# A change to a kernel

A Trainium2 kernel in raw Bass. Each change is traced through the code before it is run; then its result is given, and at the end why.

## The inputs

From the reference program:

~~~python
kernel_name = 'mk_adj_preln_d2_adj_128_8f1b4a'
~~~

The reference program's inputs, by name, type and shape:

~~~text
x: float32 [16, 1024, 128]
adj: float32 [1024, 1024]
L0_gnn_weight: float32 [128, 128]
L0_gnn_bias: float32 [128]
L1_gnn_w3_w: float32 [128, 256]
L1_gnn_w3_b: float32 [128]
L1_gnn_u3_w: float32 [128, 128]
L1_gnn_u3_b: float32 [128]
L1_gnn_w4_w: float32 [128, 256]
L1_gnn_w4_b: float32 [128]
L1_gnn_w5_w: float32 [128, 256]
L1_gnn_w5_b: float32 [128]
L1_gnn_u5_w: float32 [128, 128]
L1_gnn_u5_b: float32 [128]
~~~

## The kernel

This version passes the check below. Parts that the changes do not touch are left out, as marked.

~~~python
import concourse.bass as bass
from concourse import mybir
from contextlib import ExitStack
def gnn_kernel(nc, x, adj, w0, b0, w3, b3, u3, c3, w4, b4, w5, b5, u5, c5, out):
    F32 = mybir.dt.float32
    F32R = mybir.dt.float32r
    F16 = mybir.dt.float16
    I32 = mybir.dt.int32
    ACT = mybir.ActivationFunctionType
    ALU = mybir.AluOpType
    BATCHES, NODES, D = x.shape
    P = 128
    BLOCKS = NODES // P
    HALF = NODES // 2
    HB = BLOCKS // 2
    PAIRS = BATCHES // 2
    STEPS = 5
    HRS = 2 + 2 * STEPS
    LAST = HRS - 1
    QS = 2 * STEPS
# ... lines 21 to 30 stand in the diff
    x_dram = x.rearrange("n (p b) d -> n p (b d)", b=BLOCKS)
# ... lines 32 to 34 left out
    with ctx:
        def sb(name, shape, dt=F32):
            return ctx.enter_context(nc.sbuf_tensor(name, shape, dt))
# ... lines 38 to 41 left out
        def sem(name):
            return ctx.enter_context(nc.semaphore(name))
        adj_hi = sb("adj_hi", [P, BLOCKS, NODES], F16)
        adj_lo = sb("adj_lo", [P, BLOCKS, NODES], F16)
# ... lines 46 to 67 stand in the diff
        x_in = two("x_in", [P, BLOCKS, D])
        x1 = two("x1", [P, BLOCKS, D])
        y = two("y", [P, BLOCKS, D])
# ... lines 71 to 75 left out
        h16_hi = two("h16_hi", [P, NODES], F16)
        h16_lo = two("h16_lo", [P, NODES], F16)
# ... lines 78 to 81 left out
        rstd = two("rstd", [P, BLOCKS])
# ... lines 83 to 91 stand in the diff
        rh_lo = sb("rh_lo", [P, NODES], F16)
        cand = sb("cand", [P, NODES])
        w_in = cand[:, 0:6 * D].rearrange("p (k d) -> p k d", d=D)
        ps_m = [bank("ps_m0"), bank("ps_m1")]
        ps_v = [bank("ps_v0"), bank("ps_v1")]
# ... lines 97 to 113 stand in the diff
        bias_done = sem("bias_done")
        adjT_done = sem("adjT_done")
        adj_hi_done = sem("adj_hi_done")
        adj_lo_done = sem("adj_lo_done")
        x_loaded = [sem(f"x_loaded{s}") for s in range(2)]
        stored = [sem(f"stored{s}") for s in range(2)]
        turn_asked = sem("turn_asked")
        turned_hi = [sem(f"turned_hi{k}") for k in range(2)]
        turned_lo = [sem(f"turned_lo{k}") for k in range(2)]
        big_done = sem("big_done")
        h_done = sem("h_done")
        end_done = sem("end_done")
        hu_done = sem("hu_done")
# ... lines 127 to 131 left out
        m_hi_done = sem("m_hi_done")
        h16_hi_done = sem("h16_hi_done")
        nh_hi_done = sem("nh_hi_done")
        hu_copied = sem("hu_copied")
        r_ready = sem("r_ready")
        z_ready = sem("z_ready")
# ... lines 138 to 144 stand in the diff
        m_lo_done = sem("m_lo_done")
        h16_lo_done = sem("h16_lo_done")
        nh_lo_done = sem("nh_lo_done")
        r_sum = sem("r_sum")
# ... lines 149 to 163 left out
        def cols(half):
            return slice(half * HALF, (half + 1) * HALF)
        def blks(half):
            return slice(half * HB, (half + 1) * HB)
        def flat(t, half):
            return t[:, blks(half), :].rearrange("p b d -> p (b d)")
# ... lines 170 to 186 left out
        def before_all(p):
            return type(p) is int and p == 0
# ... lines 189 to 192 left out
        def n_steps(p, j, i):
            return QS * p + (max(j - 2, 0) + 2 * i)
# ... lines 195 to 200 left out
        def moments(e, p, layer, slot):
            n, op = n_stats(p, layer, slot), moment_op[layer]
            c = MOMENT_OPS * n
            st, v, t, r, g = stats[slot], var_eps[slot], newton[slot], rstd[slot], gap[slot]
            def wait_apart(done):
                e.wait_ge(op, c + done)
                if e is nc.gpsimd:
                    e.sem_inc(moment_asked, 1)
            e.wait_ge(stats_done[layer], n + 1)
            e.tensor_tensor(mean[slot][:, :], st[:, :, 1], st[:, :, 4], op=ALU.add)
            e.tensor_tensor(g[:, :], st[:, :, 1], st[:, :, 4], op=ALU.subtract)
            e.tensor_tensor(v[:, :], st[:, :, 2], st[:, :, 5], op=ALU.add).then_inc(op, 1)
            e.wait_ge(op, c + 1)
            e.tensor_tensor(g[:, :], g[:, :], g[:, :], op=ALU.mult)
            e.tensor_scalar(mean[slot][:, :], mean[slot][:, :], -0.5, None, ALU.mult)
            e.tensor_scalar(v[:, :], v[:, :], 1.0 / D, EPS, ALU.mult, ALU.add).then_inc(op, 1)
            wait_apart(2)
            e.tensor_scalar(g[:, :], g[:, :], 0.25, None, ALU.mult).then_inc(op, 1)
            e.wait_ge(op, c + 3)
            e.tensor_tensor(v[:, :], v[:, :], g[:, :], op=ALU.add).then_inc(op, 1)
            wait_apart(4)
            e.tensor_scalar(r[:, :].bitcast(I32), v[:, :].bitcast(I32), -0.5, RSQRT_GUESS, ALU.mult, ALU.add)
            e.tensor_scalar(g[:, :], v[:, :], 0.5, None, ALU.mult).then_inc(op, 1)
            for k in range(NEWTON_STEPS):
                last_by = SCALE16 if k == NEWTON_STEPS - 1 else 1.0
                e.wait_ge(op, c + 4 * k + 5)
                e.tensor_tensor(t[:, :], r[:, :], r[:, :], op=ALU.mult).then_inc(op, 1)
                e.wait_ge(op, c + 4 * k + 6)
                if e is nc.vector:
                    e.scalar_tensor_tensor(out=t[:, :], in0=t[:, :], scalar=-last_by, in1=g[:, :],
                                           op0=ALU.mult, op1=ALU.mult).then_inc(op, 1)
                    e.wait_ge(op, c + 4 * k + 7)
                    e.scalar_tensor_tensor(out=r[:, :], in0=t[:, :], scalar=1.5 * last_by, in1=r[:, :],
                                           op0=ALU.add, op1=ALU.mult).then_inc(op, 2)
                    continue
                e.tensor_tensor(t[:, :], t[:, :], g[:, :], op=ALU.mult).then_inc(op, 1)
                wait_apart(4 * k + 7)
                e.tensor_scalar(t[:, :], t[:, :], -last_by, 1.5 * last_by, ALU.mult, ALU.add).then_inc(op, 1)
                e.wait_ge(op, c + 4 * k + 8)
                e.tensor_tensor(r[:, :], r[:, :], t[:, :], op=ALU.mult).then_inc(op, 1)
            e.wait_ge(op, c + MOMENT_OPS - 1)
            e.tensor_tensor(shift[slot][:, :], mean[slot][:, :], r[:, :], op=ALU.mult).then_inc(op, 1)
        block = ctx.enter_context(nc.Block())
        @block.sync
        def _(sp):
# ... lines 246 to 249 left out
            def store(p, slot):
                sp.wait_ge(out_ready, 2 * (2 * p + slot + 1))
                sp.dma_start(out_dram[bass.ds(2 * p + slot, 1), :, :].rearrange("n p f -> p (n f)"),
                             y[slot][:, :, :].rearrange("p b d -> p (b d)")).then_inc(stored[slot], 16)
            load_x(0, 0)
# ... lines 255 to 267 stand in the diff
                if turns(p, j):
                    n, other = n_steps(p, j, i) - 1, 1 - j % 2
                    to_hi, to_lo = (nh_hi[other], nh_lo[other]) if 3 <= j < LAST else (n16_hi, n16_lo)
                    for half in range(2):
                        for done, source, dest, turned in ((h16_hi_done, h16_hi[other], to_hi, turned_hi),
                                                           (h16_lo_done, h16_lo[other], to_lo, turned_lo)):
                            sp.wait_ge(done, 2 * n + half + 1)
                            sp.sem_inc(turn_asked, 1)
                            sp.dma_start_transpose(dest[:, blks(half), :], source[:, cols(half)]
                                                   ).then_inc(turned[half], 16)
                if j == 2 and not after_all(p):
                    for slot in range(2):
                        sp.wait_ge(x1_ready, 2 * (2 * p + slot + 1))
# ... lines 281 to 287 left out
            for slot in range(2):
                sp.wait_ge(stored[slot], 16 * (PAIRS + 1))
        @block.gpsimd
        def _(pool):
            pool.memset(ones[:, :], 1.0)
            pool.memset(ident[:, :], 0.0).then_inc(ident_done, 1)
            pool.wait_ge(ident_done, 1)
# ... lines 295 to 302 stand in the diff
                    last = nc.gpsimd.tensor_scalar(y[slot][:, b, :], x_in[slot][:, b, :], rstd[slot][:, b:b + 1],
                                                   shift[slot][:, b:b + 1], ALU.mult, ALU.add)
                last.then_inc(y_layer0_ready, 1)
            def rest_first_h(p, slot):
                pool.wait_ge(h_hi_first_done, 2 * p + slot + 1)
                for half in range(2):
                    c = cols(half)
# ... lines 310 to 320 stand in the diff
                    rest_first_h(p, slot)
# ... lines 322 to 325 left out
        @block.tensor
# ... lines 327 to 333 stand in the diff
                        pe.wait_ge(adj_hi_done, 2 * (b - 3) + half + 1)
                        pe.wait_ge(adj_lo_done, 2 * (b - 3) + half + 1)
                    for k in range(HB):
                        last = nc.tensor.transpose(ps_adj[2 * (b % 3) + half][:, k * P:(k + 1) * P],
# ... lines 338 to 349 stand in the diff
            def big(p, j, i, half, blocks):
                slot = j % 2
                for k in blocks:
                    part = k // HB
                    if half == 0 and k % HB == 0 and j < 4:
                        pe.wait_ge(nh_hi_done, 2 * (4 * p + j) + part + 1)
                        pe.wait_ge(nh_lo_done, 2 * (4 * p + j) + part + 1)
                    elif half == 0 and k % HB == 0:
                        pe.wait_ge(turned_hi[part], 16 * (n_steps(p, j, i) - 1))
                        pe.wait_ge(turned_lo[part], 16 * (n_steps(p, j, i) - 1))
                    for n, (a, b) in enumerate(((nh_hi, adj_hi), (nh_hi, adj_lo), (nh_lo, adj_hi))):
                        last = nc.tensor.matmul(ps_m[half][:, :], a[slot][:, k, :], b[:, k, cols(half)],
# ... lines 362 to 381 stand in the diff
                    last = nc.tensor.transpose(ps_v[half][:, k * P:(k + 1) * P], h[slot][:, c:c + P], ident[:, :])
                last.then_inc(done, 1)
            def transpose_y(p, slot):
                pe.wait_ge(y0_ready, n_stats(p, 1, slot) + 1)
                pe.wait_ge(y1_ready, n_stats(p, 1, slot) + 1)
                for half in range(2):
                    for k in range(HB):
                        last = nc.tensor.transpose(ps_v[half][:, k * P:(k + 1) * P],
                                                   y[slot][:, half * HB + k, :], ident[:, :])
                    last.then_inc(yT_done, 1)
# ... lines 392 to 396 left out
            def half_round(p, j, i):
# ... lines 398 to 421 left out
                big(p, j, i, 0, range(cut, BLOCKS))
# ... lines 423 to 429 stand in the diff
                if j < 2:
                    if j == 1:
                        pe.wait_ge(l0_ready, 2 * n_l0(p, 1))
                    elif first:
                        pe.wait_ge(w_hi_done, 1)
                        pe.wait_ge(w_lo_done, 1)
                    else:
                        pe.wait_ge(z_sum, q)
                    for half in range(2):
                        pe.wait_ge(m_hi_done, 2 * g + half + 1)
# ... lines 440 to 474 left out
                else:
                    pe.wait_ge(cand_ready, 2 * q)
# ... lines 477 to 479 left out
            for half in range(2):
                pe.wait_ge(h_ready, 2 * QS * PAIRS - 1 + half)
# ... lines 482 to 510 stand in the diff
                act.wait_ge(y_layer0_ready, n_stats(p, 0, slot) + 1)
                round_y(slot, 0)
                round_y(slot, 1)
            def normalise1(p, slot):
# ... lines 515 to 520 left out
                last.then_inc(y0_ready, 1)
# ... lines 522 to 527 left out
            def round_first_h(p, j):
                act.wait_ge(y_copied, 2 * n_l0(p, j))
# ... lines 530 to 553 stand in the diff
            def half_round(p, j, i):
                slot, g, q = j % 2, n_all(p, j, i), n_steps(p, j, i)
                first, final = before_all(p) and j == 0, after_all(p)
                other = 1 - slot
                if j > 2 or (j == 0 and not first):
                    candidate(q - 1)
                if turns(p, j):
                    for half in range(2):
                        act.wait_ge(h_ready, 2 * (q - 1) + half + 1)
                        nc.scalar.activation(h16_hi[other][:, cols(half)], h[other][:, cols(half)], ACT.Copy
# ... lines 564 to 570 stand in the diff
                if j == 0 and not first:
# ... lines 572 to 581 left out
                if j in (1, 2):
                    for half in range(2):
                        act.wait_ge(yT_done, 2 * n_l0(p, other) + half + 1)
                        nc.scalar.activation(h[other][:, cols(half)], ps_v[half][:, :], ACT.Relu
                                             ).then_inc(y_copied, 1)
                if j < 2:
# ... lines 588 to 594 stand in the diff
                            act.wait_ge(z_sum, q)
# ... lines 596 to 609 left out
                for half in range(2):
                    c = cols(half)
                    act.wait_ge(rh_done, 2 * q + half + 1)
                    nc.scalar.activation(rh_hi[:, c], rh[:, c], ACT.Copy).then_inc(rh_hi_done, 1)
# ... lines 614 to 618 left out
            pair_schedule(act, half_round)
# ... lines 620 to 664 stand in the diff
                nc.vector.tensor_add(bias[:, BR:BR + 1], bias_in[:, 2:3], bias_in[:, 1:2])
                nc.vector.tensor_add(bias[:, BV:BV + 1], bias_in[:, 3:4], bias_in[:, 4:5])
# ... lines 667 to 680 stand in the diff
                if blocks[-1] == BLOCKS - 1:
                    last.then_inc(stats_done[layer], 1)
            def layernorm1(p, slot):
# ... lines 684 to 687 left out
                for b in range(HB, BLOCKS):
                    last = nc.vector.tensor_scalar(y[slot][:, b, :], x1[slot][:, b, :], rstd[slot][:, b:b + 1],
                                                   shift[slot][:, b:b + 1], ALU.mult, ALU.add)
                last.then_inc(y1_ready, 1)
            def split_y(n, slot):
                for half in range(2):
                    dve.wait_ge(nh_hi_done, 2 * n + half + 1)
# ... lines 695 to 707 stand in the diff
                    dve.wait_ge(cand_ready, 2 * q + half + 1)
                    nc.vector.scalar_tensor_tensor(out=cand[:, c], in0=cand[:, c], scalar=SCALE16, in1=h[slot][:, c],
                                                   op0=ALU.mult, op1=ALU.subtract).then_inc(diff_done, 1)
# ... lines 711 to 720 left out
            def rest_h16(slot, q):
                for half in range(2):
                    c = cols(half)
                    dve.wait_ge(h16_hi_done, 2 * q + half + 1)
                    nc.vector.tensor_sub(h16_lo[slot][:, c], h[slot][:, c], h16_hi[slot][:, c]
                                         ).then_inc(h16_lo_done, 1)
            def output(n, slot, q):
                for half in range(2):
                    dve.wait_ge(turned_lo[half], 16 * (q + 1))
                    nc.vector.scalar_tensor_tensor(out=flat(y[slot], half), in0=flat(n16_lo, half),
                                                   scalar=1.0 / SCALE16, in1=flat(x1[slot], half),
                                                   op0=ALU.mult, op1=ALU.add).then_inc(out_lo_ready, 1)
                for half in range(2):
                    dve.wait_ge(turned_hi[half], 16 * (q + 1))
                    dve.wait_ge(out_lo_ready, 2 * n + half + 1)
                    nc.vector.scalar_tensor_tensor(out=flat(y[slot], half), in0=flat(n16_hi, half),
                                                   scalar=1.0 / SCALE16, in1=flat(y[slot], half),
# ... lines 738 to 756 stand in the diff
                first, final = before_all(p) and j == 0, after_all(p)
                if j in (1, 2):
                    for half in range(2):
                        n = 2 * (n_l0(p, j) - 1) + half + 1
                        dve.wait_ge(h_done, n)
                        nc.vector.tensor_add(flat(x1[other], half), flat(x_in[other], half), ps_v[half][:, :]
                                             ).then_inc(x1_ready, 1)
# ... lines 764 to 783 stand in the diff
                    rest_turned_weights()
# ... lines 785 to 803 stand in the diff
                for half in range(2):
# ... lines 805 to 811 stand in the diff
                    split_y(4 * p + 4, other)
                for half in range(2):
                    c = cols(half)
                    dve.wait_ge(r_ready, 2 * q + half + 1)
                    nc.vector.tensor_mul(rh[:, c], rh[:, c], h[slot][:, c]).then_inc(rh_done, 1)
                for half in range(2):
                    c = cols(half)
                    dve.wait_ge(rh_hi_done, 2 * q + half + 1)
                    nc.vector.tensor_sub(rh_lo[:, c], rh[:, c], rh_hi[:, c]).then_inc(rh_lo_done, 1)
# ... lines 821 to 827 stand in the diff
                if j in (3, LAST - 1) and not final:
                    dve.wait_ge(x_loaded[slot], 16 * (p + 2))
                    statistics(0, slot)
# ... lines 831 to 856 left out
~~~

## The check

Each version is built for the chip and then run in the instruction-level simulator with its race detector on. The run must end, and the outputs must be finite and agree with the reference within bounds. A version can fail by a data race, a semaphore race, a deadlock, NaN or inf, wrong values, a read of memory that it has not written, or a refusal by the build. The simulator fills memory that was never written with NaN and refuses most reads of bytes that still belong to an earlier tile.

## Change 1, to the kernel above

~~~diff
--- before.py
+++ after.py
@@ -21,10 +21,11 @@
     AHEAD = 2
     EPS = 1e-5
     SCALE16 = 4096.0
-    SCALE16_EXP = 12
-    TOP_EXP = 13
+    TOP_EXP = 15
+    M_SCALE = 2.0 ** -26
+    M_EXP = TOP_EXP + 12 - 26 - TOP_EXP
     EXP_UNIT = float(1 << 23)
-    ADJ_LEAST, U_LEAST = 37.0, 107.0
+    LEAST_EXP = 37.0
     NEWTON_STEPS = 3
     MOMENT_OPS = 6 + 4 * NEWTON_STEPS
     RSQRT_GUESS = float(0x5F3759DF)
@@ -46,22 +47,24 @@
         adj_in = sb("adj_in", [P, BLOCKS, NODES])
         ident = sb("ident", [P, P])
         ones = sb("ones", [P, P])
-        row_max = sb("row_max", [P, BLOCKS])
-        row_exp = sb("row_exp", [P, BLOCKS], I32)
-        row_scale = sb("row_scale", [P, BLOCKS])
-        row_inv = sb("row_inv", [P, BLOCKS])
-        diag = sb("diag", [P, BLOCKS, P])
-        spread = sb("spread", [P, NODES])
+        block_max = sb("block_max", [P, BLOCKS])
+        tops = sb("tops", [P, 2])
+        top_diag = sb("top_diag", [P, 2, P])
+        top = sb("top", [P, 2])
+        top_exp = sb("top_exp", [P, 2], I32)
+        top_scale = sb("top_scale", [P, 2])
+        top_inv = sb("top_inv", [P, 2])
+        m_inv = sb("m_inv", [P, 1])
+        l0_inv = sb("l0_inv", [P, 1])
         L0, WZ, WR, WV, UZR, UV = range(6)
         w_raw = sb("w_raw", [P, 6, D])
-        w_hi = sb("w_hi", [P, 4, D], F32R)
-        w_lo = sb("w_lo", [P, 4, D], F32R)
-        u_hi = sb("u_hi", [P, 2, D], F16)
-        u_lo = sb("u_lo", [P, 2, D], F16)
-        u_max = sb("u_max", [P, 2])
-        u_exp = sb("u_exp", [P, 2], I32)
-        u_scale = sb("u_scale", [P, 2])
-        u_inv = sb("u_inv", [P, 2])
+        w_hi = sb("w_hi", [P, 6, D], F16)
+        w_lo = sb("w_lo", [P, 6, D], F16)
+        w_max = sb("w_max", [P, 5])
+        u5_max = sb("u5_max", [P, 1])
+        w_exp = sb("w_exp", [P, 4], I32)
+        w_scale = sb("w_scale", [P, 4])
+        w_inv = sb("w_inv", [P, 4])
         BZ, BR, BV, B0 = range(4)
         bias_in = sb("bias_in", [P, 6])
         bias = sb("bias", [P, 4])
@@ -83,9 +86,8 @@
         var_eps = two("var_eps", [P, BLOCKS])
         newton = two("newton", [P, BLOCKS])
         shift = two("shift", [P, BLOCKS])
-        m = sb("m", [P, NODES])
-        m_hi = sb("m_hi", [P, NODES], F32R)
-        m_lo = sb("m_lo", [P, NODES], F32R)
+        m_hi = sb("m_hi", [P, NODES], F16)
+        m_lo = sb("m_lo", [P, NODES], F16)
         hu = sb("hu", [P, NODES])
         rh = sb("rh", [P, NODES])
         rh_hi = sb("rh_hi", [P, NODES], F16)
@@ -97,17 +99,18 @@
         ps_u = [bank("ps_u0"), bank("ps_u1")]
         ps_r = [bank("ps_r0"), bank("ps_r1")]
         ps_adj = ps_r + ps_v + ps_u
+        w0_in = sem("w0_in")
         weights_in = sem("weights_in")
         biases_in = sem("biases_in")
         adj_in_done = [sem(f"adj_in_done{k}") for k in range(BLOCKS)]
         ident_done = sem("ident_done")
-        row_op = sem("row_op")
-        u_op = sem("u_op")
-        adj_scaled = sem("adj_scaled")
-        diag_done = sem("diag_done")
-        spread_done = sem("spread_done")
-        spread_ready = sem("spread_ready")
+        top_op = sem("top_op")
+        top_spread = sem("top_spread")
+        top_ready = sem("top_ready")
+        w_op = sem("w_op")
         w_sum = sem("w_sum")
+        w_maxed = sem("w_maxed")
+        w_scaled = sem("w_scaled")
         wT_done = sem("wT_done")
         w_hi_done = sem("w_hi_done")
         w_lo_done = sem("w_lo_done")
@@ -138,7 +141,6 @@
         rh_hi_done = sem("rh_hi_done")
         cand_ready = sem("cand_ready")
         h_hi_first_done = sem("h_hi_first_done")
-        m_ready = sem("m_ready")
         l0_ready = sem("l0_ready")
         y0_ready = sem("y0_ready")
         y_copied = sem("y_copied")
@@ -255,13 +257,6 @@
             for b in range(BLOCKS):
                 sp.dma_start(adj_in[:, b, :], adj_dram[b, :, :]).then_inc(adj_in_done[b], 16)
             load_x(0, 1)
-            for n, w in enumerate((w3, w4, w5)):
-                sp.dma_start(w_in[:, 2 * n:2 * n + 2, :], w.rearrange("o (a c) -> o a c", a=2)
-                             ).then_inc(weights_in, 16)
-            for k, w in ((UZR, u3), (UV, u5), (L0, w0)):
-                sp.dma_start(w_raw[:, k, :], w).then_inc(weights_in, 16)
-            for n, v in enumerate((b3, c3, b4, b5, c5, b0)):
-                sp.dma_start(bias_in[:, n:n + 1], v.rearrange("(d a) -> d a", a=1)).then_inc(biases_in, 16)
             for slot in range(2):
                 sp.sem_inc(stored[slot], 16)
             def half_round(p, j, i):
@@ -295,8 +290,7 @@
             pool.affine_select(out=ident[:, :], in_=ident[:, :], compare_op=ALU.not_equal, fill=1.0, base=0,
                                pattern=[[-1, P]], channel_multiplier=1).then_inc(ident_done, 1)
             def layernorm0(p, slot):
-                if not (before_all(p) and slot == 0):
-                    moments(nc.gpsimd, p, 0, slot)
+                moments(nc.gpsimd, p, 0, slot)
                 pool.wait_ge(moment_op[0], MOMENT_OPS * (n_stats(p, 0, slot) + 1))
                 pool.sem_inc(moment_asked, 1)
                 for b in range(BLOCKS):
@@ -310,11 +304,34 @@
                     last = nc.gpsimd.tensor_tensor(h16_lo[slot][:, c], h[slot][:, c], h16_hi[slot][:, c],
                                                    op=ALU.subtract)
                 last.then_inc(h_lo_first_done, 1)
+            def scale_weights():
+                Z, R, V, U = range(4)
+                pool.wait_ge(top_ready, 1)
+                pool.wait_ge(w_maxed, 1)
+                nc.gpsimd.tensor_scalar(u5_max[:, :], w_max[:, 4:5], 1.0 / SCALE16, None, ALU.mult)
+                nc.gpsimd.tensor_scalar(w_max[:, V:V + 1], w_max[:, V:V + 1], m_inv[:, :], 1.0, ALU.mult, ALU.mult
+                                        ).then_inc(w_op, 1)
+                pool.wait_ge(w_op, 1)
+                nc.gpsimd.tensor_scalar(w_max[:, V:V + 1], w_max[:, V:V + 1], u5_max[:, :], None, ALU.max
+                                        ).then_inc(w_op, 1)
+                pool.wait_ge(w_op, 2)
+                nc.gpsimd.tensor_scalar(w_exp[:, :], w_max[:, 0:4].bitcast(I32), 1.0 / EXP_UNIT, LEAST_EXP,
+                                        ALU.mult, ALU.max).then_inc(w_op, 1)
+                pool.wait_ge(w_op, 3)
+                nc.gpsimd.tensor_scalar(w_scale[:, :].bitcast(I32), w_exp[:, :], -EXP_UNIT,
+                                        (254 + TOP_EXP) * EXP_UNIT, ALU.mult, ALU.add)
+                nc.gpsimd.tensor_scalar(w_inv[:, :].bitcast(I32), w_exp[:, :], EXP_UNIT, -TOP_EXP * EXP_UNIT,
+                                        ALU.mult, ALU.add).then_inc(w_op, 1)
+                pool.wait_ge(w_op, 4)
+                nc.gpsimd.tensor_scalar(w_inv[:, Z:R + 1], w_inv[:, Z:R + 1], m_inv[:, :], 1.0, ALU.mult, ALU.mult)
+                nc.gpsimd.tensor_scalar(w_inv[:, U:U + 1], w_inv[:, U:U + 1], 1.0 / SCALE16, 1.0, ALU.mult, ALU.mult)
+                for w, by, also in ((WZ, Z, 1.0), (WR, R, 1.0), (WV, V, m_inv[:, :]), (UZR, U, 1.0),
+                                    (UV, V, 1.0 / SCALE16)):
+                    last = nc.gpsimd.tensor_scalar(w_raw[:, w, :], w_raw[:, w, :], w_scale[:, by:by + 1], also,
+                                                   ALU.mult, ALU.mult)
+                last.then_inc(w_scaled, 1)
             layernorm0(0, 0)
-            pool.wait_ge(row_op, 4 * BLOCKS)
-            nc.gpsimd.tensor_tensor(diag[:, :, :], ident[:, None, :].broadcast_to([P, BLOCKS, P]),
-                                    row_inv[:, :, None].broadcast_to([P, BLOCKS, P]), op=ALU.mult
-                                    ).then_inc(diag_done, 1)
+            scale_weights()
             layernorm0(0, 1)
             with pool.Fori(0, PAIRS - 1) as p:
                 for slot in range(2):
@@ -327,7 +344,7 @@
         def _(pe):
             pe.wait_ge(ident_done, 2)
             def transpose_adj(b):
-                pe.wait_ge(adj_scaled, b + 1)
+                pe.wait_ge(adj_in_done[b], 16)
                 source = adj_in[:, b, :].rearrange("p (q k) -> p k q", k=BLOCKS)
                 for half in range(2):
                     if b >= 3:
@@ -338,12 +355,17 @@
                                                    source[:, half * HB + k, :], ident[:, :])
                     last.then_inc(adjT_done, 1)
             def transpose_weights():
-                pe.wait_ge(w_sum, 1)
+                pe.wait_ge(w_scaled, 1)
                 for k in range(1, 6):
                     last = nc.tensor.transpose(ps_r[k // 5][:, (k - 1) % 4 * D:((k - 1) % 4 + 1) * D],
                                                w_raw[:, k, :], ident[:, :])
                 last.then_inc(wT_done, 1)
-            for b in range(BLOCKS - 2):
+            for b in range(3):
+                transpose_adj(b)
+            pe.wait_ge(top_op, 4)
+            nc.tensor.matmul(ps_m[0][:, 0:2 * P], ones[:, :], top_diag[:, :, :].rearrange("p k n -> p (k n)"),
+                             start=True, stop=True).then_inc(top_spread, 1)
+            for b in range(3, BLOCKS - 2):
                 transpose_adj(b)
             pe.wait_ge(adj_hi_done, BLOCKS)
             pe.wait_ge(adj_lo_done, BLOCKS)
@@ -362,20 +384,11 @@
                                                 start=(k == 0 and n == 0), stop=(k == BLOCKS - 1 and n == 2))
                 if blocks[-1] == BLOCKS - 1:
                     last.then_inc(big_done, 1)
-            def spread_rows():
-                pe.wait_ge(diag_done, 1)
-                for half in range(2):
-                    last = nc.tensor.matmul(ps_v[half][:, :], ones[:, :], flat(diag, half), start=True, stop=True)
-                last.then_inc(spread_done, 1)
-            def pair_product(bank_out, hi, lo, w, a_hi, a_lo, half, start, stop):
+            def product(bank_out, w, a_hi, a_lo, half, start=True, stop=True):
                 c = cols(half)
-                nc.tensor.matmul(bank_out[:, :], hi[:, w, :], a_hi[:, c], start=start, stop=False)
-                nc.tensor.matmul(bank_out[:, :], hi[:, w, :], a_lo[:, c], start=False, stop=False)
-                return nc.tensor.matmul(bank_out[:, :], lo[:, w, :], a_hi[:, c], start=False, stop=stop)
-            def product(bank_out, w, a_hi, a_lo, half, start=True, stop=True):
-                if w >= UZR:
-                    return pair_product(bank_out, u_hi, u_lo, w - UZR, a_hi, a_lo, half, start, stop)
-                return pair_product(bank_out, w_hi, w_lo, w, a_hi, a_lo, half, start, stop)
+                nc.tensor.matmul(bank_out[:, :], w_hi[:, w, :], a_hi[:, c], start=start, stop=False)
+                nc.tensor.matmul(bank_out[:, :], w_hi[:, w, :], a_lo[:, c], start=False, stop=False)
+                return nc.tensor.matmul(bank_out[:, :], w_lo[:, w, :], a_hi[:, c], start=False, stop=stop)
             def transpose_h(slot, half, done):
                 for k in range(HB):
                     c = (half * HB + k) * P
@@ -423,7 +436,6 @@
                 if first:
                     pe.wait_ge(adj_hi_done, 2 * BLOCKS)
                     pe.wait_ge(adj_lo_done, 2 * BLOCKS)
-                    spread_rows()
                 big(p, j, i, 1, range(BLOCKS))
                 if first:
                     transpose_weights()
@@ -482,29 +494,30 @@
                 transpose_h(1, half, end_done)
         @block.scalar
         def _(act):
+            act.dma_start(w_raw[:, L0, :], w0).then_inc(w0_in, 16)
             nc.scalar.preload_act_table(ACT.Sigmoid)
-            def scale_adj(b):
-                act.wait_ge(row_op, 4 * b + 3)
-                nc.scalar.activation(adj_in[:, b, :], adj_in[:, b, :], ACT.Identity,
-                                     scale=row_scale[:, b:b + 1]).then_inc(adj_scaled, 1)
+            act.wait_ge(adj_in_done[HB - 1], 16)
+            for n, w in enumerate((w3, w4, w5)):
+                act.dma_start(w_in[:, 2 * n:2 * n + 2, :], w.rearrange("o (a c) -> o a c", a=2)
+                              ).then_inc(weights_in, 16)
+            for k, w in ((UZR, u3), (UV, u5)):
+                act.dma_start(w_raw[:, k, :], w).then_inc(weights_in, 16)
+            for n, v in enumerate((b3, c3, b4, b5, c5, b0)):
+                act.dma_start(bias_in[:, n:n + 1], v.rearrange("(d a) -> d a", a=1)).then_inc(biases_in, 16)
             def round_adj(b):
                 for half in range(2):
                     act.wait_ge(adjT_done, 2 * b + half + 1)
                     nc.scalar.activation(adj_hi[:, blks(half), b * P:(b + 1) * P],
                                          ps_adj[2 * (b % 3) + half][:, :].rearrange("p (k q) -> p k q", q=P),
-                                         ACT.Copy).then_inc(adj_hi_done, 1)
+                                         ACT.Identity, scale=top_scale[:, 0:1]).then_inc(adj_hi_done, 1)
             def round_weights():
-                act.wait_ge(weights_in, 6 * 16)
-                nc.scalar.activation(w_hi[:, L0, :], w_raw[:, L0, :], ACT.Copy).then_inc(w_hi_done, 1)
+                act.wait_ge(w0_in, 16)
+                nc.scalar.activation(w_hi[:, L0, :], w_raw[:, L0, :], ACT.Identity, scale=top_scale[:, 1:2]
+                                     ).then_inc(w_hi_done, 1)
             def round_turned_weights():
                 act.wait_ge(wT_done, 1)
-                nc.scalar.activation(w_hi[:, 1:4, :].rearrange("p k d -> p (k d)"), ps_r[0][:, 0:3 * D], ACT.Copy)
-                nc.scalar.activation(u_hi[:, 0, :], ps_r[0][:, 3 * D:4 * D], ACT.Copy)
-                nc.scalar.activation(u_hi[:, 1, :], ps_r[1][:, 0:D], ACT.Copy).then_inc(w_hi_done, 1)
-            def copy_spread():
-                act.wait_ge(spread_done, 1)
-                for half in range(2):
-                    nc.scalar.activation(spread[:, cols(half)], ps_v[half][:, :], ACT.Copy).then_inc(spread_ready, 1)
+                nc.scalar.activation(w_hi[:, 1:5, :].rearrange("p k d -> p (k d)"), ps_r[0][:, :], ACT.Copy)
+                nc.scalar.activation(w_hi[:, 5, :], ps_r[1][:, 0:D], ACT.Copy).then_inc(w_hi_done, 1)
             def round_y(slot, half):
                 nc.scalar.activation(flat(nh_hi[slot], half), flat(y[slot], half), ACT.Relu).then_inc(nh_hi_done, 1)
             def round_y0(p, slot):
@@ -530,24 +543,21 @@
                 nc.scalar.activation(h16_hi[j - 1][:, :], h[j - 1][:, :], ACT.Copy
                                      ).then_inc(h_hi_first_done, 1)
             def round_m(g, half):
-                act.wait_ge(m_ready, 2 * g + half + 1)
-                nc.scalar.activation(m_hi[:, cols(half)], m[:, cols(half)], ACT.Copy).then_inc(m_hi_done, 1)
+                act.wait_ge(big_done, 2 * g + half + 1)
+                nc.scalar.activation(m_hi[:, cols(half)], ps_m[half][:, :], ACT.Copy, scale=M_SCALE
+                                     ).then_inc(m_hi_done, 1)
             def copy_hu(q):
                 for half in range(2):
                     act.wait_ge(hu_done, 2 * q + half + 1)
                     nc.scalar.activation(hu[:, cols(half)], ps_u[half][:, :], ACT.Identity,
-                                         scale=u_inv[:, 0:1]).then_inc(hu_copied, 1)
+                                         scale=w_inv[:, 3:4]).then_inc(hu_copied, 1)
             def candidate(q):
                 for half in range(2):
                     act.wait_ge(v_done, 2 * q + half + 1)
                     nc.scalar.activation(cand[:, cols(half)], ps_v[half][:, :], ACT.Tanh,
-                                         bias=bias[:, BV:BV + 1], scale=u_inv[:, 1:2]).then_inc(cand_ready, 1)
-            scale_adj(0)
-            scale_adj(1)
-            round_adj(0)
-            for b in range(1, BLOCKS):
-                if b + 1 < BLOCKS:
-                    scale_adj(b + 1)
+                                         bias=bias[:, BV:BV + 1], scale=w_inv[:, 2:3]).then_inc(cand_ready, 1)
+            act.wait_ge(top_ready, 1)
+            for b in range(BLOCKS):
                 round_adj(b)
                 if b == HB - 1:
                     round_y0(0, 0)
@@ -564,7 +574,6 @@
                                              ).then_inc(h16_hi_done, 1)
                 if first:
                     round_weights()
-                    copy_spread()
                 round_m(g, 0)
                 if j in (1, 2):
                     normalise1(p, other)
@@ -588,7 +597,7 @@
                     for half in range(2):
                         act.wait_ge(l0_done, 2 * n_l0(p, j) + half + 1)
                         nc.scalar.activation(h[slot][:, cols(half)], ps_u[half][:, :], ACT.Identity,
-                                             bias=bias[:, B0:B0 + 1]).then_inc(l0_ready, 1)
+                                             bias=bias[:, B0:B0 + 1], scale=l0_inv[:, :]).then_inc(l0_ready, 1)
                     if j == 1:
                         round_first_h(p, j)
                         if not before_all(p):
@@ -620,45 +629,54 @@
             candidate(QS * PAIRS - 1)
         @block.vector
         def _(dve):
-            def row_power(b):
-                c = 4 * b
-                part = slice(b, b + 1)
+            def block_top(b):
                 dve.wait_ge(adj_in_done[b], 16)
-                nc.vector.tensor_reduce(row_max[:, part], adj_in[:, b, :], axis=mybir.AxisListType.X, op=ALU.max,
-                                        apply_absolute_value=True).then_inc(row_op, 1)
-                dve.wait_ge(row_op, c + 1)
-                nc.vector.tensor_scalar(row_exp[:, part], row_max[:, part].bitcast(I32), 1.0 / EXP_UNIT, ADJ_LEAST,
-                                        ALU.mult, ALU.max).then_inc(row_op, 1)
-                dve.wait_ge(row_op, c + 2)
-                nc.vector.tensor_scalar(row_scale[:, part].bitcast(I32), row_exp[:, part], -EXP_UNIT,
-                                        (254 + TOP_EXP) * EXP_UNIT, ALU.mult, ALU.add).then_inc(row_op, 1)
-                nc.vector.tensor_scalar(row_inv[:, part].bitcast(I32), row_exp[:, part], EXP_UNIT,
-                                        -(TOP_EXP + SCALE16_EXP) * EXP_UNIT, ALU.mult, ALU.add).then_inc(row_op, 1)
+                last = nc.vector.tensor_reduce(block_max[:, b:b + 1], adj_in[:, b, :], axis=mybir.AxisListType.X,
+                                               op=ALU.max, apply_absolute_value=True)
+                if b == BLOCKS - 1:
+                    last.then_inc(top_op, 1)
+            def top_factors():
+                dve.wait_ge(w0_in, 16)
+                nc.vector.tensor_reduce(tops[:, 1:2], w_raw[:, L0, :], axis=mybir.AxisListType.X, op=ALU.max,
+                                        apply_absolute_value=True)
+                dve.wait_ge(top_op, 1)
+                nc.vector.tensor_reduce(tops[:, 0:1], block_max[:, :], axis=mybir.AxisListType.X, op=ALU.max
+                                        ).then_inc(top_op, 1)
+                dve.wait_ge(top_op, 2)
+                dve.wait_ge(ident_done, 2)
+                for k in range(2):
+                    nc.vector.tensor_scalar(top_diag[:, k, :], ident[:, :], tops[:, k:k + 1], None, ALU.mult
+                                            ).then_inc(top_op, 1)
+                dve.wait_ge(top_spread, 1)
+                nc.vector.tensor_reduce(top[:, :], ps_m[0][:, 0:2 * P].rearrange("p (k n) -> p k n", k=2),
+                                        axis=mybir.AxisListType.X, op=ALU.max).then_inc(top_op, 1)
+                dve.wait_ge(top_op, 5)
+                nc.vector.tensor_scalar(top_exp[:, :], top[:, :].bitcast(I32), 1.0 / EXP_UNIT, LEAST_EXP,
+                                        ALU.mult, ALU.max).then_inc(top_op, 1)
+                dve.wait_ge(top_op, 6)
+                nc.vector.tensor_scalar(top_inv[:, :].bitcast(I32), top_exp[:, :], EXP_UNIT, -TOP_EXP * EXP_UNIT,
+                                        ALU.mult, ALU.add).then_inc(top_op, 1)
+                nc.vector.tensor_scalar(top_scale[:, :].bitcast(I32), top_exp[:, :], -EXP_UNIT,
+                                        (254 + TOP_EXP) * EXP_UNIT, ALU.mult, ALU.add)
+                dve.wait_ge(top_op, 7)
+                nc.vector.tensor_scalar(m_inv[:, :], top_inv[:, 0:1], 2.0 ** -M_EXP, None, ALU.mult)
+                nc.vector.tensor_scalar(l0_inv[:, :], top_inv[:, 0:1], 2.0 ** -M_EXP, top_inv[:, 1:2],
+                                        ALU.mult, ALU.mult).then_inc(top_ready, 1)
             def rest_adj(b):
                 for half in range(2):
                     dve.wait_ge(adj_hi_done, 2 * b + half + 1)
                     part = (slice(None), blks(half), slice(b * P, (b + 1) * P))
-                    nc.vector.tensor_sub(adj_lo[part], ps_adj[2 * (b % 3) + half][:, :].rearrange(
-                        "p (k q) -> p k q", q=P), adj_hi[part]).then_inc(adj_lo_done, 1)
+                    nc.vector.scalar_tensor_tensor(
+                        out=adj_lo[part], in0=ps_adj[2 * (b % 3) + half][:, :].rearrange("p (k q) -> p k q", q=P),
+                        scalar=top_scale[:, 0:1], in1=adj_hi[part], op0=ALU.mult, op1=ALU.subtract
+                        ).then_inc(adj_lo_done, 1)
             def sum_weights():
-                dve.wait_ge(weights_in, 6 * 16)
+                dve.wait_ge(weights_in, 5 * 16)
                 nc.vector.tensor_add(w_raw[:, WZ:WV + 1, :], w_in[:, 0:6:2, :], w_in[:, 1:6:2, :]
-                                     ).then_inc(u_op, 1)
-                nc.vector.tensor_reduce(u_max[:, :], w_raw[:, UZR:UV + 1, :], axis=mybir.AxisListType.X, op=ALU.max,
-                                        apply_absolute_value=True).then_inc(u_op, 1)
-                dve.wait_ge(u_op, 2)
-                nc.vector.tensor_scalar(u_exp[:, :], u_max[:, :].bitcast(I32), 1.0 / EXP_UNIT, U_LEAST,
-                                        ALU.mult, ALU.max).then_inc(u_op, 1)
-                dve.wait_ge(u_op, 3)
-                nc.vector.tensor_scalar(u_scale[:, :].bitcast(I32), u_exp[:, :], -EXP_UNIT,
-                                        (254 + TOP_EXP) * EXP_UNIT, ALU.mult, ALU.add).then_inc(u_op, 1)
-                nc.vector.tensor_scalar(u_inv[:, :].bitcast(I32), u_exp[:, :], EXP_UNIT,
-                                        -(TOP_EXP + SCALE16_EXP) * EXP_UNIT, ALU.mult, ALU.add).then_inc(u_op, 1)
-                dve.wait_ge(u_op, 5)
-                nc.vector.tensor_scalar(w_raw[:, UZR, :], w_raw[:, UZR, :], u_scale[:, 0:1], None, ALU.mult)
-                nc.vector.tensor_scalar(w_raw[:, UV, :], w_raw[:, UV, :], u_scale[:, 1:2], None, ALU.mult)
-                nc.vector.tensor_scalar(w_raw[:, WV, :], w_raw[:, WV, :], u_scale[:, 1:2], SCALE16,
-                                        ALU.mult, ALU.mult).then_inc(w_sum, 1)
+                                     ).then_inc(w_sum, 1)
+                dve.wait_ge(w_sum, 1)
+                nc.vector.tensor_reduce(w_max[:, :], w_raw[:, WZ:UV + 1, :], axis=mybir.AxisListType.X, op=ALU.max,
+                                        apply_absolute_value=True).then_inc(w_maxed, 1)
             def sum_biases():
                 dve.wait_ge(biases_in, 6 * 16)
                 nc.vector.tensor_add(bias[:, BZ:BZ + 1], bias_in[:, 0:1], bias_in[:, 1:2])
@@ -667,14 +685,14 @@
                 nc.vector.tensor_copy(bias[:, B0:B0 + 1], bias_in[:, 5:6]).then_inc(bias_done, 1)
             def rest_weights():
                 dve.wait_ge(w_hi_done, 1)
-                nc.vector.tensor_sub(w_lo[:, L0, :], w_raw[:, L0, :], w_hi[:, L0, :].bitcast(F32)
-                                     ).then_inc(w_lo_done, 1)
+                nc.vector.scalar_tensor_tensor(out=w_lo[:, L0, :], in0=w_raw[:, L0, :], scalar=top_scale[:, 1:2],
+                                               in1=w_hi[:, L0, :], op0=ALU.mult, op1=ALU.subtract
+                                               ).then_inc(w_lo_done, 1)
             def rest_turned_weights():
                 dve.wait_ge(w_hi_done, 2)
-                nc.vector.tensor_sub(w_lo[:, 1:4, :].rearrange("p k d -> p (k d)"), ps_r[0][:, 0:3 * D],
-                                     w_hi[:, 1:4, :].rearrange("p k d -> p (k d)").bitcast(F32))
-                nc.vector.tensor_sub(u_lo[:, 0, :], ps_r[0][:, 3 * D:4 * D], u_hi[:, 0, :])
-                nc.vector.tensor_sub(u_lo[:, 1, :], ps_r[1][:, 0:D], u_hi[:, 1, :]).then_inc(w_lo_done, 1)
+                nc.vector.tensor_sub(w_lo[:, 1:5, :].rearrange("p k d -> p (k d)"), ps_r[0][:, :],
+                                     w_hi[:, 1:5, :].rearrange("p k d -> p (k d)"))
+                nc.vector.tensor_sub(w_lo[:, 5, :], ps_r[1][:, 0:D], w_hi[:, 5, :]).then_inc(w_lo_done, 1)
             def statistics(layer, slot, blocks=range(BLOCKS)):
                 for b in blocks:
                     last = nc.vector.bn_stats(stats[slot][:, b, :], (x_in, x1)[layer][slot][:, b, :])
@@ -695,13 +713,11 @@
                     nc.vector.scalar_tensor_tensor(out=flat(nh_lo[slot], half), in0=flat(y[slot], half),
                                                    scalar=0.0, in1=flat(nh_hi[slot], half),
                                                    op0=ALU.max, op1=ALU.subtract).then_inc(nh_lo_done, 1)
-            def take_m(g, half):
-                dve.wait_ge(big_done, 2 * g + half + 1)
-                nc.vector.tensor_mul(m[:, cols(half)], ps_m[half][:, :], spread[:, cols(half)]).then_inc(m_ready, 1)
             def rest_m(g, half):
                 dve.wait_ge(m_hi_done, 2 * g + half + 1)
-                nc.vector.tensor_sub(m_lo[:, cols(half)], m[:, cols(half)], m_hi[:, cols(half)].bitcast(F32)
-                                     ).then_inc(m_lo_done, 1)
+                nc.vector.scalar_tensor_tensor(out=m_lo[:, cols(half)], in0=ps_m[half][:, :], scalar=M_SCALE,
+                                               in1=m_hi[:, cols(half)], op0=ALU.mult, op1=ALU.subtract
+                                               ).then_inc(m_lo_done, 1)
             def new_state_begin(slot, q):
                 for half in range(2):
                     c = cols(half)
@@ -738,19 +754,17 @@
                                                    op0=ALU.mult, op1=ALU.add).then_inc(out_ready, 1)
             dve.wait_ge(x_loaded[0], 16)
             statistics(0, 0)
-            moments(nc.vector, 0, 0, 0)
-            row_power(0)
-            row_power(1)
             for b in range(BLOCKS):
-                if b + 2 < BLOCKS:
-                    row_power(b + 2)
+                block_top(b)
+            top_factors()
+            for b in range(BLOCKS):
                 rest_adj(b)
                 if b == HB - 1:
                     split_y(0, 0)
                 if b == BLOCKS - 3:
+                    sum_weights()
                     dve.wait_ge(x_loaded[1], 16)
                     statistics(0, 1)
-                    sum_weights()
             def half_round(p, j, i):
                 slot, g, q = j % 2, n_all(p, j, i), n_steps(p, j, i)
                 other = 1 - slot
@@ -764,20 +778,15 @@
                         dve.wait_ge(x1_ready, n)
                         statistics(1, other, range(half * HB, (half + 1) * HB))
                     layernorm1(p, other)
-                    take_m(g, 0)
                     rest_m(g, 0)
-                    take_m(g, 1)
                     rest_m(g, 1)
                     if j == 1:
                         split_y(4 * p + 2, other)
                         if not before_all(p):
                             output(2 * p - 1, 1, q - 1)
                 elif first:
-                    dve.wait_ge(spread_ready, 2)
-                    take_m(g, 0)
                     rest_weights()
                     rest_m(g, 0)
-                    take_m(g, 1)
                     rest_m(g, 1)
                     split_y(1, 1)
                     sum_biases()
@@ -785,19 +794,15 @@
                 elif j == 0:
                     new_state_begin(1, q - 1)
                     new_state_end(1, q - 1)
-                    take_m(g, 0)
                     rest_h16(1, q - 1)
                     rest_m(g, 0)
                     split_y(4 * p + 1, 1)
-                    take_m(g, 1)
                     rest_m(g, 1)
                 else:
                     new_state_begin(other, q - 1)
                     new_state_end(other, q - 1)
-                    take_m(g, 0)
                     rest_h16(other, q - 1)
                     rest_m(g, 0)
-                    take_m(g, 1)
                     rest_m(g, 1)
                 if j < 2:
                     return
@@ -805,7 +810,8 @@
                     c = cols(half)
                     dve.wait_ge(hu_copied, 2 * q + half + 1)
                     dve.wait_ge(r_done, 2 * q + half + 1)
-                    nc.vector.tensor_add(rh[:, c], ps_r[half][:, :], hu[:, c]).then_inc(r_sum, 1)
+                    nc.vector.scalar_tensor_tensor(out=rh[:, c], in0=ps_r[half][:, :], scalar=w_inv[:, 1:2],
+                                                   in1=hu[:, c], op0=ALU.mult, op1=ALU.add).then_inc(r_sum, 1)
                 if j == 2:
                     split_y(4 * p + 3, other)
                 if j == LAST and not final:
@@ -821,7 +827,9 @@
                 dve.wait_ge(z_done, 2 * (q + 1))
                 for half in range(2):
                     c = cols(half)
-                    last = nc.vector.tensor_add(z[slot][:, c], ps_u[half][:, :], hu[:, c])
+                    last = nc.vector.scalar_tensor_tensor(out=z[slot][:, c], in0=ps_u[half][:, :],
+                                                          scalar=w_inv[:, 0:1], in1=hu[:, c],
+                                                          op0=ALU.mult, op1=ALU.add)
                 last.then_inc(z_sum, 1)
                 if j == LAST:
                     output(2 * p, 0, q - 1)
~~~

### Trace

1. The diff, hunk by hunk.
 - Constants: TOP_EXP 15, M_SCALE 2^-26, M_EXP = 15+12-26-15 = -14, one LEAST_EXP.
 - SBUF: the row buffers, `diag`, `spread`, `m` and the u_* tiles go. The top_* tiles, `block_max`, `m_inv`, `l0_inv`, `w_max`, `u5_max`, `w_exp`, `w_scale` and `w_inv` come. `w_hi`, `w_lo`, `m_hi`, `m_lo` become F16.
 - Semaphores: row_op, u_op, adj_scaled, diag/spread and m_ready go. w0_in, top_op, top_spread, top_ready, w_op, w_maxed, w_scaled come.
 - sync: the weight and bias loads leave; scalar issues them.
 - gpsimd: `moments` for the first slot moves here; `scale_weights` is new.
 - tensor: `transpose_adj` waits for the DMA; a matmul of `ones` by `top_diag` writes `ps_m[0]`; `spread_rows` goes; one `product` remains.
 - scalar: scaling joins the evacuation; `round_m` reads `ps_m`.
 - vector: `block_top`, `top_factors`, scaled remainders; `take_m` goes; the r and z sums gain a factor from `w_inv`.

2. The top_op count. Eight `block_top` reduces run, the last one raising top_op to 1. The `tops[:, 1:2]` reduce has no increment, the `tops[:, 0:1]` reduce gives 2, two diagonals give 4, `top` gives 5, `top_exp` 6, `top_inv` 7. The waits are 1, 2, 4 (PE), 5, 6, 7, and each is reached. All increments are on vector. Are the unsignalled reduces covered? The Trainium skill calls VectorE's queue strict FIFO and says the next operation starts after the pipe drains unless it is not held. It also warns that this gives no read-after-write safety. Here each reader waits on a later vector instruction's completion, and that completion follows the earlier one in the FIFO. `top_scale` has no increment, but `l0_inv` after it raises top_ready. Vector's own reads of `top_scale` in `rest_adj` wait on adj_hi_done, which scalar raises only after top_ready. That closes.

3. Can startup deadlock? PE transposes blocks 0..2 into the six `ps_adj` banks, which needs only DMAs and ident_done 2. It then waits top_op 4, which needs `x_loaded[0]`, all adjacency DMAs, w0_in and ident_done. Vector waits top_spread, which PE gives without any evacuation. Scalar waits top_ready, then rounds block 0. PE's block 3 waits adj_hi_done and adj_lo_done at 1, and both follow. For w0_in, scalar issues that DMA before any wait. No cycle is found.

4. Is `ps_m[0]` free? The spread matmul writes 256 columns, one KiB of the bank. Vector's `top` reduce reads it before top_ready. The first `big` follows `pe.wait_ge(adj_hi_done, BLOCKS)`, which follows top_ready. `ones` was memset on gpsimd before the two ident instructions, and PE waits ident_done 2 first. Closed.

5. First moments on gpsimd. `moments(nc.gpsimd, 0, 0, 0)` waits stats_done[0] ≥ 1, which vector's `statistics(0, 0)` gives. The op increments are 5, then 4·3 = 12, then one: 18 = 6+4·3. Only gpsimd now raises it here, and `layernorm0` waits 18. Middle: scalar's `round_y0(0, 0)` after block 3 waits for gpsimd's y, and vector's `split_y(0, 0)` waits for scalar. Gpsimd needs only the first statistics for that. Closed.

6. `scale_weights`. Gpsimd waits top_ready and w_maxed. Vector reaches `sum_weights` at b = 5, after `split_y(0, 0)`, so gpsimd's y for slot 0 is already out. `layernorm0(0, 1)` follows w_scaled, and its statistics come after `sum_weights` on vector, which waits for nothing from that normalisation. The w_op counts 1, 2, 3, 4 meet the waits. All reads stay in one partition, hence in one Q7 core. `w_max` has five columns (WZ..UV); 0:4 are Z, R, V, U, and column 4 is folded into V through `u5_max`. Pointer scalars are fp32 [P,1], and nothing on gpsimd touches PSUM.

7. A pattern needs testing: in `moments` and `layernorm0`, a gpsimd wait just before a `tensor_scalar` is followed by `sem_inc(moment_asked, 1)`. The waits in `scale_weights` have none. Is that separation required? The Trainium skill does not say, and the ordering of the bytes does not depend on it, since the wait still precedes the instruction. It remains an open risk about the build, not a demonstrated fault.

8. Scales. For exponent e the scale is 2^(142-e) and the inverse bits (e-15) give 2^(e-142). m stored = m·2^12·2^(142-e)·2^-26, so true m = stored·2^14·top_inv, matching `2.0 ** -M_EXP`. L0 uses one global factor because `w0` is not transposed, and `l0_inv` multiplies both inverses. The other weights are scaled by source row, which becomes the output partition after the transpose, so `w_inv` per partition is right. Z and R carry m_inv in the inverse; U carries 1/4096; V folds m_inv and 1/4096 into its two weights. Each agrees with the states scaled by 4096.

9. FP16 range. If the exponent conversion rounds to nearest, scaled tops stay at or below 49152; if it truncates, they lie below 65536, and only a mantissa above about 1.9995 overflows 65504. The inputs' drawing is left out, so that narrow case cannot be excluded. For m with 1024 nodes (HALF = 512, one bank), y near 5 (20480 scaled) and every adjacency entry at 49152, 1024·49152·20480/2^26 is 15360, well inside. Remainders near 2^-11 of the value stay clear of fp16's floor for usual sizes. LEAST_EXP 37 gives scale 232·2^23, still a positive int32.

10. Is `ps_m` held longer than PE expects? `rest_m` now reads `ps_m[half]` after m_hi_done, so PE must not rewrite until m_lo_done. PE's products read `m_lo` as an operand, so the wait on m_lo_done must stand before them; its line is left out (440-474). The next round's `big` into a half's bank is issued after that half's product in PE's stream. Scalar and vector do not read one bank together, since vector waits for m_hi_done of that half.

11. The removed `take_m` took its m_ready waits with it; `round_m` waits big_done with the same 2g+half+1. In a middle trip vector does `new_state_begin/end`, `rest_h16`, then `rest_m`; scalar does `candidate`, h16, then m. No reversed wait appears.

12. Turned weights and operands. `w_hi[:, 1:5]` takes 4·128 = 512 columns of `ps_r[0]`, and index 5 takes `ps_r[1]`. `w_inv` is finished before w_scaled, from which wT_done and all later products descend, so copy_hu, tanh and the r and z sums read finished bytes. PSUM writes are fp32; each vector instruction has one PSUM tensor input. `w_in` lies in `cand`, and its read precedes w_scaled, long before tanh writes there. SBUF use falls.

13. Weighing. No printed line breaks. The riskiest new access is vector's late read of `ps_m` in `rest_m`, closed by PE's need of m_lo before its products. Remaining doubts are the unseparated gpsimd waits (a build refusal) and the fp16 top. The forecast is that this version passes.

Verdict before the run: it passes the check (chance of passing: 70 in 100).

### Result

The version failed with a semaphore race.

~~~text
SemaphoreRace: SP (I-144) increments semaphore 132:turned_hi1 from 16 to 32 and is not ordered after PE (I-1286)'s wait for it >= 16, which can be met by SP (I-113) (incremented it to 16) and also by this update: on hardware the wait may pass after either.
~~~

## Trying a fix

SP's I-144 raises `turned_hi1` from 16 to 32, and nothing orders it after PE's I-1286 wait for 16, nor after the completion of I-113. This is likely round j = 4. There `big` waits for 16 at k = HB, after PE has likely issued the candidate products that release scalar's `h16_hi_done`. Before the change vector ran `take_m(g, 0)`, with its wait for big_done 2g+1, before `rest_h16`. SP must pass half 0's `h16_lo_done` before half 1's hi transpose, so that wait closed the order. Removing `take_m` removed it; `rest_m` waits only afterwards. The repair needs big_done 2g+1 before `rest_h16`, which also covers `turned_lo[1]`. The j == 0 branch lost the same order and gets it back.

~~~diff
--- before.py
+++ after.py
@@ -795,4 +795,5 @@
                     new_state_begin(1, q - 1)
                     new_state_end(1, q - 1)
+                    dve.wait_ge(big_done, 2 * g + 1)
                     rest_h16(1, q - 1)
                     rest_m(g, 0)
@@ -802,4 +803,5 @@
                     new_state_begin(other, q - 1)
                     new_state_end(other, q - 1)
+                    dve.wait_ge(big_done, 2 * g + 1)
                     rest_h16(other, q - 1)
                     rest_m(g, 0)
~~~

PE's half 0 of `big` completes only after both part 1 waits, so h16_lo_done, and SP's next half 1 transposes behind it, now follow those waits. The waits stand where `take_m(g, 0)` stood, with the same count, so they add no cycle that the passing version lacked. `big_done` is raised by PE alone and in order. What remains is a fault hidden until now, in the fp16 scales or another order that `take_m` supplied. Chance of passing: 83 in 100.

The patched version passed the check.

The run confirms that the restored waits close the reported race and that no second fault hid behind it; nothing was run on a chip. The patch cures the fault. It gives up the freedom to run `rest_h16` before half 0 of `big` ends. The j == 0 wait was not tested alone, and nothing printed needs it: PE waits for turns "elif half == 0 and k % HB == 0", at j of 4 or more, and vector's own waits for earlier turns in `output` stand before its `rest_h16` of the j == 0 round. Where the candidate products stand was a guess, since those lines are left out.

## Why change 1 failed

For a wait for at least a count, a later increment is safe once it is ordered after that wait, or after the increments that the wait counted. One counter serves the turns of both slots, so each turn depends on such an edge. For half 1, before the change, vector's own `big_done` wait supplied it, as a side effect of taking the product.

A chip could be harmed: nothing printed in the failing version makes SP await the first turn, and the Trainium skill's DMA page warns that a later DMA's early completions can fill a shared count, so PE could read stale `nh_hi[0]`. Not run.

The trace in hindsight. Step 11 went wrong. It says "The removed `take_m` took its m_ready waits with it; `round_m` waits big_done" and closes with "No reversed wait appears." It looked for a cycle and took moving the `big_done` wait to scalar as equivalent. It never asked what vector's own wait had ordered behind it. No step visited `turned_hi`, though SP's loop, the two-slot counter and PE's `16 * (n_steps(p, j, i) - 1)` are printed.

Step 10 is also weak: "PE must not rewrite until m_lo_done" states a need, while the line that meets it is left out. The patched version passes with that read unchanged. Step 13's "No printed line breaks" falls with step 11, and the access it calls riskiest is not the one reported. Step 7's fear of a build refusal did not come true, since the failing version was built and simulated, and the patch leaves those waits alone. The counts in steps 2, 5 and 9 recount correctly.

To carry over. When a wait is deleted or moved to another engine, list everything the old engine did after it, and check whether any counter relied on that order to keep a later increment behind an earlier wait, or behind the increments that the wait counted. A counter shared by two slots is one such case.
